# A change to a kernel

A Trainium2 kernel in raw Bass. Each change is traced through the code before it is run; then its result is given, and at the end why.

## The inputs

From the reference program:

~~~python
kernel_name = 'mk_seq_postln_d1_jaxref_r4_b829c3'
~~~

The reference program's inputs, by name, type and shape:

~~~text
L0_attn_x: float32 [8, 512, 256]
L0_attn_norm1_w: float32 [256]
L0_attn_norm1_b: float32 [256]
L0_attn_gate_w: float32 [256, 512]
L0_attn_gate_b: float32 [512]
L0_attn_state_w: float32 [256, 256]
L0_attn_state_b: float32 [256]
L0_attn_out_w: float32 [256, 256]
L0_attn_out_b: float32 [256]
L0_attn_norm2_w: float32 [256]
L0_attn_norm2_b: float32 [256]
L0_attn_mlp_w1: float32 [256, 1024]
L0_attn_mlp_b1: float32 [1024]
L0_attn_mlp_w2: float32 [1024, 256]
L0_attn_mlp_b2: float32 [256]
L0_ffn_ln_gamma: float32 [256]
L0_ffn_ln_beta: float32 [256]
L0_ffn_abel_w: float32 [256, 256]
L0_ffn_abel_b: float32 [256]
L0_ffn_moe_gate_w: float32 [256, 8]
L0_ffn_moe_gate_b: float32 [8]
L0_ffn_ew1: float32 [8, 256, 512]
L0_ffn_eb1: float32 [8, 512]
L0_ffn_ew2: float32 [8, 512, 256]
L0_ffn_eb2: float32 [8, 256]
L0_ffn_gens: float32 [3, 256, 256]
L0_ffn_gc_w: float32 [512, 1]
L0_ffn_gc_b: float32 [1]
~~~

## The kernel

This version passes the check below. Parts that the changes do not touch are left out, as marked.

~~~python
import concourse.bass as bass
from concourse import mybir
from contextlib import ExitStack
F32 = mybir.dt.float32
BF16 = mybir.dt.bfloat16
I32 = mybir.dt.int32
U32 = mybir.dt.uint32
ALU = mybir.AluOpType
ACT = mybir.ActivationFunctionType
AX = mybir.AxisListType
P = 128
BATCHES, TOKENS, D = 8, 512, 256
KC = D // P
TT = TOKENS // P
# ... lines 15 to 18 left out
FC = FE // P
# ... lines 20 to 23 left out
REGION = NTILES * P
HOME, FIRST = 2 * D, 2 * D + 2
# ... lines 26 to 32 stand in the diff
def split_product(nc, dst, lhs, rhs, terms, start=True, stop=True):
    n, last = 0, None
    total = 3 * terms
    for k in range(terms):
        for a, b in ((0, 0), (0, 1), (1, 0)):
            last = nc.tensor.matmul(dst, lhs(a, k), rhs(b, k), start=start and n == 0,
# ... lines 39 to 41 left out
GENS = 3
SQ_MAX = 20
R177 = 177.0 ** 0.5
C3 = 2.0 / 3.0
C1, C2 = C3 * (1 + R177) / 88, C3 * (1 + R177) / 352
C4 = (-271 + 29 * R177) / (315 * C3)
C5, C6 = 11 * (-1 + R177) / (1260 * C3), 11 * (-9 + R177) / (5040 * C3)
C7 = (89 - R177) / (5040 * C3 * C3)
CY2 = (857 - 58 * R177) / 630
def phase_a(nc, t, kept, scratch, added):
    (ident, gamma, beta, wdense, wtop, gate_part, tef, tile_expert, tile_row, nowhere, turnmat) = [kept[n] for n in (
        "ident", "gamma", "beta", "wdense", "wtop", "gate_part", "tef", "tile_expert", "tile_row", "nowhere", "turnmat")]
    ab_dram, abx_dram, zs_dram = scratch["abel"], scratch["abx"], scratch["zs"]
    ctx = ExitStack()
    with ctx:
        def sb(name, shape, dt=F32):
            return ctx.enter_context(nc.sbuf_tensor(name, shape, dt))
# ... lines 59 to 61 left out
        def sem(name):
            used.append(ctx.enter_context(nc.semaphore(name)))
            return used[-1]
        neg_half = sb("neg_half", [P, 2 * TT])
        eps_t = sb("eps_t", [P, TT])
        n1w, n1b = sb("n1w", [P, KC]), sb("n1b", [P, KC])
# ... lines 68 to 72 left out
        state_b_row = sb("state_b_row", [P, D])
        vectors = [(n1w, "n1w"), (n1b, "n1b"), (n2w, "n2w"), (n2b, "n2b"), (gate_b, "gate_b"),
# ... lines 75 to 82 left out
        weights = [(gate_w, "gate_w", KC, 2 * D), (state_w, "state_w", KC, D), (out_w, "out_w", KC, D),
# ... lines 84 to 87 left out
        mean_b = sb("mean_b", [P, 1])
# ... lines 89 to 101 left out
        x_in = sb("x_in", [P, 2, TT, D])
        x_ob = sb("x_ob", [P, TT, D])
        x_res = sb("x_res", [P, 2, TT, D])
        st1, mv1, rs1 = sb("st1", [P, TT, 6]), sb("mv1", [P, TT, 2]), sb("rs1", [P, TT])
# ... lines 106 to 108 left out
        z1 = sb("z1", [P, TT, D])
        xn = sb("xn", [P, KC, TOKENS])
        xn_s = sb("xn_s", [P, 2, KC, TOKENS], BF16)
# ... lines 112 to 127 left out
        MAT = GENS * KC * D
# ... lines 129 to 134 left out
        A, A2, U, L, X, aT = [shared[:, n * MAT:(n + 1) * MAT].rearrange("p (g k d) -> p g k d", g=GENS, k=KC)
                              for n in range(6)]
# ... lines 137 to 143 stand in the diff
        abx = staged[:, 0, TT * D:2 * TT * D].rearrange("p (t d) -> p t d", t=TT)
        z4T_s = staged[:, 1, TT * D:2 * TT * D].bitcast(BF16).rearrange("p (k n) -> p k n", k=2 * KC)
# ... lines 146 to 164 left out
        bank = [pb(f"bank{k}", [P, 512]) for k in range(8)]
        def token_pair(k):
            return bank[k][:, :].rearrange("p (t d) -> p t d", t=2)
        vec_in, w_head, w_tail = sem("vec_in"), sem("w_head"), sem("w_tail")
        w_in = [sem("w_in_even"), sem("w_in_odd")]
        mean_done, ident_done = sem("mean_done"), sem("ident_done")
        x_loaded = sem("x_loaded")
        st1_r, mv1_r, ve1_r, rs1_r, z1_r = [sem(n) for n in ("st1_r", "mv1_r", "ve1_r", "rs1_r", "z1_r")]
        st2_r, mv2_r, ve2_r, rs2_r, z2_r = [sem(n) for n in ("st2_r", "mv2_r", "ve2_r", "rs2_r", "z2_r")]
        st3_r, mv3_r, ve3_r, rs3_r, z4_r = [sem(n) for n in ("st3_r", "mv3_r", "ve3_r", "rs3_r", "z4_r")]
        zT_done, xn_r, xn_head, xn_tail = [sem(n) for n in ("zT_done", "xn_r", "xn_head", "xn_tail")]
        gate_done, g_r, xg_r, g_head, g_tail, gg_head, gg_tail = [sem(n) for n in (
            "gate_done", "g_r", "xg_r", "g_head", "g_tail", "gg_head", "gg_tail")]
        zz_done, az_r, rz_r, ez_r, lz_r, delta_r, decay_r = [sem(n) for n in (
            "zz_done", "az_r", "rz_r", "ez_r", "lz_r", "delta_r", "decay_r")]
# ... lines 180 to 194 left out
        lg_r, picked_r, rank_done, pos_r, first_r, home_r, seen_r, route_r = [sem(n) for n in (
            "lg_r", "picked_r", "rank_done", "pos_r", "first_r", "home_r", "seen_r", "route_r")]
# ... lines 197 to 202 stand in the diff
        LAST = BATCHES - 1
        LAG = 2
        def mat(k):
            return bank[k][:, :].rearrange("p (c d) -> p c d", c=KC)
        block = ctx.enter_context(nc.Block())
        @block.sync
        def _(sp):
            def load_x(i, par):
                wait(sp, z1_r, TT * (i - 1))
                sp.dma_start(x_in[:, par], t["x"][i].rearrange("(t p) d -> p t d", p=P)).then_inc(x_loaded, 16)
            def lay_biases(i, par):
                wait(sp, x1_r, 2 * i)
                sp.dma_start(x_ob[:, :, :], row4("out_b_row")).then_inc(ob_set, 16)
                wait(sp, v_r, 2 * (i - 1))
                sp.dma_start(x_res[:, par], row4("mlp_b2_row")).then_inc(b2_set, 16)
# ... lines 218 to 230 left out
                sp.dma_start(abx_dram[j].rearrange("(t p) d -> p t d", p=P), abx).then_inc(abx_stored, 16)
            sp.dma_start(A, t["gens"].rearrange("g (k p) n -> p g k n", p=P)).then_inc(gens_in, 16)
# ... lines 233 to 254 stand in the diff
                if i >= LAG:
                    turn_rows(i - LAG)
# ... lines 257 to 264 left out
        def _(pool):
            nc.gpsimd.memset(ident[:, :], 0.0).then_inc(ident_done, 1)
            nc.gpsimd.memset(neg_half[:, :], -0.5)
            nc.gpsimd.memset(eps_t[:, :], EPS).then_inc(ident_done, 1)
            pool.wait_ge(ident_done, 2)
            nc.gpsimd.affine_select(out=ident[:, :], in_=ident[:, :], compare_op=ALU.not_equal, fill=1.0,
                                    base=0, pattern=[[-1, P]], channel_multiplier=1).then_inc(ident_done, 1)
# ... lines 272 to 277 stand in the diff
            nc.gpsimd.memset(rows[:, :, :, HOME:ROW], 0.0)
            nc.gpsimd.memset(ones[:, :], 1.0).then_inc(const_r, 1)
# ... lines 280 to 283 left out
            for e in range(NE):
                nc.gpsimd.memset(ebase[:, e:e + 1], float(e * REGION // P)).then_inc(const_r, 1)
# ... lines 286 to 290 left out
            pool.wait_ge(fill_r, 1)
            nc.gpsimd.memset(fill[:, :, HOME:HOME + 2].bitcast(I32), NOWHERE).then_inc(fill_r, 1)
# ... lines 293 to 303 stand in the diff
                                        ve3[:, :, :].rearrange("p a t -> p (a t)"), neg_half[:, :], ALU.pow)\
                    .then_inc(rs3_r, 1)
            def add_x(i, par):
                src = t["x"][i].rearrange("(t p) d -> p t d", p=P)
                pool.wait_ge(ob_set, 16 * i + 16)
                nc.gpsimd.dma_start(x_ob[:, :, :], src, accum_op=ALU.add).then_inc(xob_r, 16)
                pool.wait_ge(b2_set, 16 * i + 16)
                nc.gpsimd.dma_start(x_res[:, par], src, accum_op=ALU.add).then_inc(xb2_r, 16)
            def add_x1(j, par):
                pool.wait_ge(x1_r, 2 * j + 2)
                pool.wait_ge(xb2_r, 16 * j + 16)
                nc.gpsimd.dma_start(x_res[:, par], x1[:, :, :], accum_op=ALU.add).then_inc(xres_r, 16)
            def send(j):
# ... lines 317 to 319 left out
                nc.gpsimd.iota(rows[:, j % 2, :, HOME:HOME + 2].bitcast(I32), [[P, TT], [0, 1]], base=j * TOKENS,
# ... lines 321 to 325 left out
                for r in range(2):
                    for n in range(TT):
                        nc.gpsimd.indirect_dma_start(
# ... lines 329 to 335 stand in the diff
                add_x(i, i % 2)
                if i < LAST:
                    rstd(mv1, ve1_r, rs1, rs1_r, mv1_r, i + 1)
                if i > 0:
                    rstd3(i - 1)
                rstd(mv2, ve2_r, rs2, rs2_r, mv2_r, i)
# ... lines 342 to 350 left out
        def _(act):
            def weight_heads(ns):
                for n in ns:
                    tile, _, k, width = weights[n]
                    act.wait_ge(w_in[n % 2], 16 * (n // 2) + 16)
                    nc.scalar.activation(tile[:, 0],
                                         staged[:, n % 2, 0:k * width].rearrange("p (k n) -> p k n", k=k),
                                         ACT.Copy).then_inc(w_head, 1)
# ... lines 359 to 390 stand in the diff
                    wait(act, g_tail if c < KC else gg_tail, i)
                    dst = g if c < KC else gg
                    nc.scalar.activation(dst[:, c % KC], bank[c][:, :], ACT.Silu,
                                         bias=gate_b[:, c:c + 1]).then_inc(g_r, 1)
                act.wait_ge(g_r, 4 * i + 4)
                wait(act, b_done, 2 * i)
                nc.scalar.activation(gg_s[:, 0], gg[:, :, :], ACT.Copy).then_inc(gg_head, 1)
            def norm2(j):
                for c in range(KC):
                    act.wait_ge(z2T_done, 2 * j + c + 1)
                    wait(act, xn2_tail, j)
                    nc.scalar.activation(xn2[:, c], bank[5 + c][:, :], ACT.Identity, bias=n2b[:, c:c + 1],
                                         scale=n2w[:, c:c + 1]).then_inc(xn2_r, 1)
            def magnitudes(i):
                act.wait_ge(zz_done, i + 1)
                wait(act, delta_r, i)
                nc.scalar.activation(az[:, :], bank[4][:, :], ACT.Abs, bias=mean_b[:, :]).then_inc(az_r, 1)
                nc.scalar.activation(rz[:, :], bank[4][:, :], ACT.Relu, bias=mean_b[:, :]).then_inc(rz_r, 1)
            def decays(i):
                nc.scalar.preload_act_table_set("natural_log_exp_and_others")
                act.wait_ge(az_r, i + 1)
                nc.scalar.activation(az[:, :], az[:, :], ACT.Exp, scale=-1.0).then_inc(ez_r, 1)
                act.wait_ge(ez_r, i + 1)
                nc.scalar.activation(az[:, :], az[:, :], ACT.Ln, bias=1.0).then_inc(lz_r, 1)
                act.wait_ge(delta_r, i + 1)
                wait(act, y_r, 2 * i)
                nc.scalar.activation(decay[:, :], delta[:, :], ACT.Exp, scale=-1.0).then_inc(decay_r, 1)
            def gelus(j, ks):
                for k in ks:
                    act.wait_ge(m_done, HC * j + k + 1)
                    wait(act, h_tail, HC * j + k + 1 - HR)
                    nc.scalar.activation(hf[:, k % HR], bank[5 + (2 + k) % 3][:, :], ACT.Gelu,
                                         bias=mlp_b1[:, k:k + 1]).then_inc(hf_r, 1)
                    act.wait_ge(hf_r, HC * j + k + 1)
                    nc.scalar.activation(h_s[:, 0, k], hf[:, k % HR], ACT.Copy).then_inc(h_head, 1)
            def us(i):
                for c in range(KC):
                    act.wait_ge(u_done, 2 * i + c + 1)
                    wait(act, q_r, 2 * i)
                    nc.scalar.activation(u[:, c], bank[c][:, :], ACT.Identity,
                                         bias=state_b[:, c:c + 1]).then_inc(u_r, 1)
            def y_heads(i):
                act.wait_ge(y_r, 2 * i + 2)
                wait(act, out_done, 2 * i)
                nc.scalar.activation(y_s[:, 0], y[:, :, :], ACT.Copy).then_inc(y_head, 1)
            def row_heads(j):
# ... lines 437 to 439 left out
                nc.scalar.activation(rows[:, j % 2, :, 0:D], z4[:, :, :], ACT.Copy).then_inc(rows_head, 1)
            def branch_gelus(j):
                wait(act, ab_stored[j % 2], 16 * (j // 2))
                wait(act, part_r, TT * (j - 1))
                wait(act, abx_r, TT * (j - 1))
# ... lines 445 to 457 stand in the diff
                    if i >= LAG:
# ... lines 459 to 469 stand in the diff
            gelus(LAST, range(0, HC // 2))
            branch_gelus(LAST - 1)
# ... lines 472 to 477 left out
        def _(dve):
# ... lines 479 to 485 left out
            def link(*ins):
                mark(*ins)
                after_mark()
            def absolute_rows(m, n):
                nc.vector.tensor_reduce(rows_sum[:, n], m.rearrange("p g k n -> p (g k) n"), AX.X, ALU.add,
# ... lines 491 to 502 stand in the diff
                    src = staged[:, n % 2, 0:k * width].rearrange("p (k n) -> p k n", k=k)
                    if name == "state_w":
                        dve.wait_ge(w_in[n % 2], 16 * (n // 2) + 16)
                        nc.vector.reduce_sum(mean_col[:, :], src, AX.X).then_inc(mean_done, 1)
                    dve.wait_ge(w_head, n + 1)
# ... lines 508 to 517 stand in the diff
            link(*[nc.vector.tensor_scalar(hits[:, n], thr[:, n], norm_all[:, n:n + 1], None, ALU.is_lt)
                   for n in range(2)])
            nc.vector.reduce_sum(hit[:, :], hits[:, :, :], AX.X).then_inc(sq_r, 1)
            dve.wait_ge(sq_r, 1)
# ... lines 522 to 552 stand in the diff
                                    1.0 / D, None, ALU.mult).then_inc(mean_done, 1)
            dve.wait_ge(mean_done, 4)
            nc.vector.tensor_copy(mean_w[:, 0], mean_full[:, :, :]).then_inc(mean_done, 1)
# ... lines 556 to 574 stand in the diff
                    nc.vector.scalar_tensor_tensor(tok_l[:, k], tok_f[:, k], gamma[:, k:k + 1], tok_h[:, k, 0:TW],
                                                   ALU.mult, ALU.subtract).then_inc(tok_r, 1)
# ... lines 577 to 580 left out
                nc.vector.tensor_tensor(tok_bf[:, :], tok_b[:, :], bank[5][0:1, 0:TW], ALU.add).then_inc(bias_r, 1)
# ... lines 582 to 584 left out
                nc.vector.tensor_tensor(tok_bl[:, :], tok_bf[:, :], bias2[0:1, 0:TW], ALU.subtract)\
                    .then_inc(bias_r, 1)
                dve.wait_ge(const_r, 4 + NE + 4)
                link(nc.vector.tensor_copy(iota8[:, :], iota8i[:, :]),
# ... lines 589 to 619 stand in the diff
                    dve.wait_ge(xob_r, 16 * j + 16)
                    wait(dve, xres_r, 16 * j)
# ... lines 622 to 624 left out
                stats(x1, st2, st2_r, mv2, mv2_r, j)
            def norm2_rows(j):
                wait(dve, z2T_done, 2 * j)
                dve.wait_ge(rs2_r, j + 1)
                normalise(z2, x1, mv2, rs2, z2_r)
            def norm2_split(j):
                dve.wait_ge(xn2_r, 2 * j + 2)
                wait(dve, m_done, HC * j)
                split(xn2_s, xn2[:, :, :], xn2_head, xn2_tail, j)
            def gates(i):
                dve.wait_ge(g_r, 4 * i + 2)
                nc.vector.tensor_tensor(g[:, :, :], g[:, :, :], xn[:, :, :], ALU.mult).then_inc(xg_r, 1)
                dve.wait_ge(xg_r, i + 1)
                wait(dve, u_done, 2 * i)
                split(g_s, g[:, :, :], g_head, g_tail, i)
            def gate_tails(i):
                dve.wait_ge(gg_head, i + 1)
                nc.vector.tensor_tensor(gg_s[:, 1], gg[:, :, :], gg_s[:, 0], ALU.subtract).then_inc(gg_tail, 1)
# ... lines 643 to 648 left out
            def gelu_tail(j, k):
                dve.wait_ge(h_head, HC * j + k + 1)
                nc.vector.tensor_tensor(h_s[:, 1, k], hf[:, k % HR], h_s[:, 0, k], ALU.subtract).then_inc(h_tail, 1)
            def scans(i):
                for c in range(KC):
                    dve.wait_ge(b_done, 2 * i + c + 1)
                    dve.wait_ge(u_r, 2 * i + c + 1)
                    nc.vector.scalar_tensor_tensor(q[:, c], bank[2 + c][:, :], state_b[:, c:c + 1], u[:, c],
                                                   ALU.add, ALU.mult).then_inc(q_r, 1)
                for c in range(KC):
                    dve.wait_ge(q_r, 2 * i + c + 1)
                    nc.vector.tensor_tensor(q[:, c], q[:, c], delta[:, :], ALU.mult).then_inc(dq_r, 1)
# ... lines 661 to 667 left out
                nc.vector.tensor_tensor(y_s[:, 1], y[:, :, :], y_s[:, 0], ALU.subtract).then_inc(y_tail, 1)
            def norm3(j, par):
# ... lines 670 to 680 left out
                nc.vector.tensor_scalar(ve3[:, 0], mv3[:, :, 1], 0.25, 0.25 * EPS, ALU.mult, ALU.add).then_inc(ve3_r, 1)
# ... lines 682 to 692 left out
            def logit_rows(j):
                for n in range(TT):
                    dve.wait_ge(gelu_r, TT * j + n + 1)
                    nc.vector.tensor_copy(logits[:, n], bank[n][:, D:TW]).then_inc(lg_r, 1)
                dve.wait_ge(lg_r, 2 * TT * j + TT)
                for n in range(TT):
                    nc.vector.tensor_tensor(logits[:, n], logits[:, n], bank[n][:, TW:TW + NE], ALU.add).then_inc(lg_r, 1)
# ... lines 700 to 741 left out
            def dots(j):
                wait(dve, part_r, TT * j)
                for n in range(TT):
                    dve.wait_ge(gelu_r, TT * j + n + 1)
                    nc.vector.scalar_tensor_tensor(scrap[:, n], abel[j % 2][:, n], 1.0, gc1_row[:, :], ALU.mult,
                                                   ALU.mult, accum_out=gate_part[:, j * TT + n:j * TT + n + 1])\
                        .then_inc(part_r, 1)
            def sums(j):
                wait(dve, abx_stored, 16 * j)
                for n in range(TT):
                    nc.vector.scalar_tensor_tensor(abx[:, n], v[:, n], rs3[:, 0, n:n + 1], abel[j % 2][:, n],
                                                   ALU.mult, ALU.add).then_inc(abx_r, 1)
            def routed(j, gj):
# ... lines 755 to 759 left out
                if j >= 0:
                    top_floats(j)
# ... lines 762 to 769 stand in the diff
                    row_tails(j)
                if i > 0:
                    norm2_split(i - 1)
                gates(i)
# ... lines 774 to 779 stand in the diff
                if j >= 0:
# ... lines 781 to 792 stand in the diff
                if i > 0:
# ... lines 794 to 846 left out
            link(nc.vector.tensor_scalar(nowhere[:, :, :], again[:, :, :], float(NOWHERE), None, ALU.mult))
# ... lines 848 to 850 left out
            link(nc.vector.tensor_scalar(wtop[:, 0], td[:, :], 1.0, None, ALU.add))
            link(nc.vector.reciprocal(wtop[:, 0], wtop[:, 0]))
            link(nc.vector.tensor_tensor(wtop[:, 1], td[:, :], wtop[:, 0], ALU.mult))
            link(nc.vector.tensor_tensor(wdense[:, :, :], oh[:, 0], over_e(wtop[:, 0]), ALU.mult),
                 nc.vector.tensor_tensor(wprod[:, :, :], oh[:, 1], over_e(wtop[:, 1]), ALU.mult))
            link(nc.vector.tensor_tensor(wdense[:, :, :], wdense[:, :, :], wprod[:, :, :], ALU.add))
        @block.tensor
        def _(pe):
            pe.wait_ge(ident_done, 3)
            def turn(src, banks, done):
                for c in range(KC):
                    for n in range(TT):
                        last = nc.tensor.transpose(bank[banks[c]][:, n * P:(n + 1) * P],
                                                   src[:, n, c * P:(c + 1) * P], ident[:, :])
                    last.then_inc(done, 1)
# ... lines 866 to 872 stand in the diff
                    if c >= KC:
                        wait(pe, x1_r, 2 * (i - 1) + c - KC + 1)
                    split_product(nc, bank[c][:, :], lambda s, k: gate_w[:, s, k, c * P:(c + 1) * P],
                                  lambda s, k: xn_s[:, s, k], KC).then_inc(gate_done, 1)
            def step_size(i):
# ... lines 878 to 880 left out
                split_product(nc, bank[4][:, :], lambda s, k: mean_w[:, s, k], lambda s, k: xn_s[:, s, k], KC)\
                    .then_inc(zz_done, 1)
            def turn2(j):
# ... lines 884 to 888 left out
                turn(z2, (5, 6), z2T_done)
# ... lines 890 to 970 left out
            def turn_mat(src, b, done):
                for m in range(KC):
                    for k in range(KC):
                        last = nc.tensor.transpose(mat(b)[:, k, m * P:(m + 1) * P], src[:, m, k * P:(k + 1) * P],
                                                   ident[:, :])
                last.then_inc(done, 1)
            def product(lhsT, rhs, b, done):
                for m in range(KC):
                    for k in range(KC):
# ... lines 980 to 986 stand in the diff
                    else:
                        pe.wait_ge(mat_r, n - GENS + s + 1)
# ... lines 989 to 1022 stand in the diff
                        branch(j, i)
                    mlp_up(i - 1, range(HC // 2, HC))
                states(i)
                if i > 0:
# ... lines 1027 to 1036 stand in the diff
            branch(LAST - 1, BATCHES)
            mlp_up(LAST, range(HC // 2, HC))
# ... lines 1039 to 1045 left out
            nc.tensor.matmul(bank[5][:, 0:NE], ones[:, :], seen[:, BATCHES % 2, :], start=True, stop=True)\
# ... lines 1047 to 1050 left out
def moe(nc, t, scratch, added, out):
    keep = ExitStack()
    with keep:
# ... lines 1054 to 1063 left out
        turnmat = ksb("turnmat", [P, KC, D])
# ... lines 1065 to 1071 left out
        neg_half = ksb("neg_half_b", [P, TT])
        eps_t = ksb("eps_t_b", [P, TT])
# ... lines 1074 to 1076 left out
def prepare(nc, t, kept):
    (ident, w1_s, w2_s, eb1, eb2r, eb2, gamma, beta, gc2_row, gc_b, neg_half, eps_t, turnmat) = [kept[n] for n in (
        "ident", "w1_s", "w2_s", "eb1", "eb2r", "eb2", "gamma", "beta", "gc2_row", "gc_b", "neg_half", "eps_t",
        "turnmat")]
    ctx = ExitStack()
    with ctx:
        def sb(name, shape, dt=F32):
            return ctx.enter_context(nc.sbuf_tensor(name, shape, dt))
        def pb(name, shape, dt=F32):
            return ctx.enter_context(nc.psum_tensor(name, shape, dt))
        def sem(name):
            return ctx.enter_context(nc.semaphore(name))
        bank = [pb(f"pbank{k}", [P, 512]) for k in range(8)]
# ... lines 1090 to 1093 left out
        vec_in = sem("p_vec_in")
# ... lines 1095 to 1100 left out
        vectors = [(eb1, "eb1"), (eb2, "eb2"), (gc2_row, "gc2_row"), (gc_b, "gc_b")]
# ... lines 1102 to 1106 left out
        def _(sp):
            def load_w1(e, par):
                wait(sp, w1_tail, KC * (e - 1))
                wait(sp, eb1_done, e - 1)
                sp.dma_start(w1_f[:, par].rearrange("p (k n) -> p k n", k=KC),
                             t["ew1"][e].rearrange("(k p) n -> p k n", p=P)).then_inc(w1_in[par], 16)
# ... lines 1113 to 1118 left out
            for tile, name in vectors:
                sp.dma_start(tile[:, :], t[name]).then_inc(vec_in, 16)
            sp.dma_start(eb2t[:, :, :], t["eb2t"].rearrange("(k p) n -> p k n", p=P)).then_inc(vec_in, 16)
# ... lines 1122 to 1125 left out
        def _(pool):
# ... lines 1127 to 1129 left out
        def _(act):
            def w1_heads(experts):
                for e in experts:
                    act.wait_ge(w1_in[e % 2], 16 * (e // 2) + 16)
                    for k in range(KC):
                        at = slice(e * (KC * FE) + k * FE, e * (KC * FE) + (k + 1) * FE)
                        nc.scalar.activation(w1_s[:, 0, at], w1_f[:, e % 2, k * FE:(k + 1) * FE], ACT.Copy,
                                             scale=gamma[:, k:k + 1]).then_inc(w1_head, 1)
# ... lines 1138 to 1145 left out
        def _(dve):
# ... lines 1147 to 1171 left out
        def _(pe):
# ... lines 1173 to 1198 left out
def experts(nc, kept, zs_dram, ys_dram):
# ... lines 1200 to 1202 left out
    with ctx:
        def sb(name, shape, dt=F32):
            return ctx.enter_context(nc.sbuf_tensor(name, shape, dt))
        def pb(name, shape, dt=F32):
            return ctx.enter_context(nc.psum_tensor(name, shape, dt))
        def sem(name):
            return ctx.enter_context(nc.semaphore(name))
# ... lines 1210 to 1235 left out
        def _(sp):
# ... lines 1237 to 1245 left out
        def _(pool):
# ... lines 1247 to 1259 left out
        def _(act):
            def gelus(q, k):
                par = k % 2
                e = act.value_load(tile_expert[0:1, bass.ds(q, 1)], min_val=0, max_val=NE - 1)
                for c in range(FC):
# ... lines 1265 to 1267 left out
                    nc.scalar.activation(hf[:, par, c], up_bank[par][c // 2][:, c % 2], ACT.Gelu,
                                         bias=eb1[:, bass.ds(e * FC + c, 1)]).then_inc(hf_r, 1)
            def results(q, k):
                par = k % 2
# ... lines 1272 to 1283 left out
        def _(dve):
# ... lines 1285 to 1298 left out
            def split_hidden(q, k):
                par = k % 2
# ... lines 1301 to 1313 left out
        def _(pe):
            def up(q, r, e):
                par = r % 2
# ... lines 1317 to 1325 left out
            def down(q, r, e):
                par = r % 2
# ... lines 1328 to 1341 left out
def combine(nc, kept, ab_dram, abx_dram, ys_dram, out):
    ident, eb2r, gc2_row, gc_b, neg_half, eps_t, wdense, wtop, gate_part = [kept[n] for n in (
# ... lines 1344 to 1346 left out
    with ctx:
        def sb(name, shape, dt=F32):
            return ctx.enter_context(nc.sbuf_tensor(name, shape, dt))
        def pb(name, shape, dt=F32):
            return ctx.enter_context(nc.psum_tensor(name, shape, dt))
        def sem(name):
            return ctx.enter_context(nc.semaphore(name))
# ... lines 1354 to 1363 left out
        st, mv, rs = sb("st_c", [P, TT, 6]), sb("mv_c", [P, 2, TT, 2]), sb("rs_c", [P, 2, TT])
# ... lines 1365 to 1397 left out
            def rstd(b):
                pool.wait_ge(mv_r, TT * b + TT)
                wait(pool, res_r, TT * (b - 1))
                nc.gpsimd.tensor_tensor(rs[:, b % 2], mv[:, b % 2, :, 1], eps_t[:, :], ALU.add).then_inc(ve_r, 1)
                pool.wait_ge(ve_r, b + 1)
                nc.gpsimd.tensor_tensor(rs[:, b % 2], rs[:, b % 2], neg_half[:, :], ALU.pow).then_inc(rs_r, 1)
# ... lines 1404 to 1420 left out
            def gates(b):
                act.wait_ge(sum_r, b + 1)
                nc.scalar.activation(gate[:, b % 2], s2[:, b % 2], ACT.Sigmoid, bias=gc_b[:, :]).then_inc(gate_r, 1)
# ... lines 1424 to 1441 left out
            def turn(b):
                wait(pe, wdT_r, b - 1)
                for n in range(TT):
                    last = nc.tensor.transpose(wdT_bank[b % 2][0:NE, n * P:(n + 1) * P], wdense[:, b * TT + n, :],
                                               ident[:, :])
                last.then_inc(wdT_done, 1)
# ... lines 1448 to 1514 left out
def kernel(**inputs):
# ... lines 1516 to 1524 left out
    L, F = "L0_attn_", "L0_ffn_"
# ... lines 1526 to 1555 left out
~~~

## The check

Each version is built for the chip and then run in the instruction-level simulator with its race detector on. The run must end, and the outputs must be finite and agree with the reference within bounds. A version can fail by a data race, a semaphore race, a deadlock, NaN or inf, wrong values, a read of memory that it has not written, or a refusal by the build. The simulator fills memory that was never written with NaN and refuses most reads of bytes that still belong to an earlier tile.

## Change 1, to the kernel above

~~~diff
--- before.py
+++ after.py
@@ -26,7 +26,6 @@
 ROW = 2 * D + 16
 TW = D + NE
 NOWHERE = 1 << 20
-WEIGHTS_AT = ((0, 1), (2, 3), (4,))
 def wait(eng, sem, value):
     if not isinstance(value, int) or value > 0:
         eng.wait_ge(sem, value)
@@ -137,7 +136,10 @@
         thr = sb("thr", [P, 2, SQ_MAX - 1])
         rows_sum, hits = sb("rows_sum", [P, 2, GENS * KC]), sb("hits", [P, 2, SQ_MAX - 1])
         norm, norm_all = sb("norm", [P, 2]), sb("norm_all", [P, 2])
-        hit, sq_f, sq_i = sb("hit", [P, 2]), sb("sq_f", [P, 3]), sb("sq_i", [P, 3], I32)
+        hit, sq_f, sq_i = sb("hit", [P, 2]), sb("sq_f", [P, 4]), sb("sq_i", [P, 4], I32)
+        coef, scaled = sb("coef", [P, 5]), sb("scaled", [P, 5])
+        COEFS = (C2 / C1, C1 / C3, C7 * C3 / C5, CY2, C3 * C5)
+        T2, QX = (C6 - C7 * C3) / (C7 * C3), C4 * C3 / CY2
         rows = sb("rows", [P, 2, TT, ROW], BF16)
         scrap = sb("scrap", [P, TT, D])
         abel = [staged[:, k, 0:TT * D].rearrange("p (t d) -> p t d", t=TT) for k in range(2)]
@@ -197,6 +199,7 @@
         gap_r, gap_exp, cnt_done = sem("gap_r"), sem("gap_exp"), sem("cnt_done")
         gens_in, thr_r, norm_r, all_norm, sq_r, mat_r, turned, aT_r, prod_done = [sem(n) for n in (
             "gens_in", "thr_r", "norm_r", "all_norm", "sq_r", "mat_r", "turned", "aT_r", "prod_done")]
+        coef_r, rhs_r = sem("coef_r"), sem("rhs_r")
         pair_turned, pair_r, pair_done, turnmat_r = [sem(n) for n in (
             "pair_turned", "pair_r", "pair_done", "turnmat_r")]
         fill_r, zs_filled = sem("fill_r"), sem("zs_filled")
@@ -233,22 +236,31 @@
             load_x(0, 0)
             for tile, name in vectors:
                 sp.dma_start(tile[:, :], t[name]).then_inc(vec_in, 16)
-            for n, (_, name, k, width) in enumerate(weights):
+            def load_weight(n):
+                _, name, k, width = weights[n]
                 wait(sp, w_tail, n - 1)
                 sp.dma_start(staged[:, n % 2, 0:k * width].rearrange("p (k n) -> p k n", k=k),
                              t[name].rearrange("(k p) n -> p k n", p=P)).then_inc(w_in[n % 2], 16)
+            load_weight(0)
+            load_weight(1)
             sp.dma_start(tok_f[:, :, 0:D], t["abel_w"].rearrange("(k p) n -> p k n", p=P)).then_inc(tok_in, 16)
             sp.dma_start(tok_f[:, :, D:TW], t["mgw"].rearrange("(k p) n -> p k n", p=P)).then_inc(tok_in, 16)
             sp.dma_start(tok_b[:, 0:D], t["abel_b"][0:1, :]).then_inc(tok_in, 16)
             sp.dma_start(tok_b[:, D:TW], t["mgb"][0:1, :]).then_inc(tok_in, 16)
+            lay_biases(0, 0)
+            load_x(1, 1)
+            load_weight(2)
             sp.wait_ge(fill_r, 2)
             for e in range(NE):
                 sp.dma_start(zs_dram[e * REGION:e * REGION + SLOT, :].rearrange("(s p) d -> p s d", p=P),
                              fill[:, :, :]).then_inc(zs_filled, 16)
+            load_weight(3)
+            load_weight(4)
             for i in range(BATCHES):
-                lay_biases(i, i % 2)
-                if i < LAST:
-                    load_x(i + 1, 1 - i % 2)
+                if i > 0:
+                    lay_biases(i, i % 2)
+                    if i < LAST:
+                        load_x(i + 1, 1 - i % 2)
                 if i == 0:
                     sp.wait_ge(bias_r, 3)
                     sp.dma_start(bias2[1:2, 0:TW], tok_bl[:, :]).then_inc(bias_set, 16)
@@ -272,6 +284,14 @@
             for k in range(SQ_MAX - 1):
                 nc.gpsimd.memset(thr[:, 0, k:k + 1], float(2 ** (k + 1))).then_inc(thr_r, 1)
                 nc.gpsimd.memset(thr[:, 1, k:k + 1], float(4 ** k)).then_inc(thr_r, 1)
+            for k, c in enumerate(COEFS):
+                nc.gpsimd.memset(coef[:, k:k + 1], float(c)).then_inc(coef_r, 1)
+            def rstd(mv, ve_r, rs, rs_r, mv_r, b):
+                pool.wait_ge(mv_r, TT * b + TT)
+                nc.gpsimd.tensor_tensor(rs[:, :], mv[:, :, 1], eps_t[:, :], ALU.add).then_inc(ve_r, 1)
+                pool.wait_ge(ve_r, b + 1)
+                nc.gpsimd.tensor_tensor(rs[:, :], rs[:, :], neg_half[:, 0:TT], ALU.pow).then_inc(rs_r, 1)
+            rstd(mv1, ve1_r, rs1, rs1_r, mv1_r, 0)
             pool.wait_ge(norm_r, 4)
             nc.gpsimd.partition_all_reduce(norm_all[:, :], norm[:, :], P, bass.bass_isa.ReduceOp.max)\
                 .then_inc(all_norm, 1)
@@ -293,11 +313,6 @@
             pool.wait_ge(const_r, 2)
             nc.gpsimd.affine_select(out=tri[:, :], in_=tri[:, :], compare_op=ALU.is_gt, fill=0.0,
                                     base=0, pattern=[[1, P]], channel_multiplier=-1).then_inc(const_r, 1)
-            def rstd(mv, ve_r, rs, rs_r, mv_r, b):
-                pool.wait_ge(mv_r, TT * b + TT)
-                nc.gpsimd.tensor_tensor(rs[:, :], mv[:, :, 1], eps_t[:, :], ALU.add).then_inc(ve_r, 1)
-                pool.wait_ge(ve_r, b + 1)
-                nc.gpsimd.tensor_tensor(rs[:, :], rs[:, :], neg_half[:, 0:TT], ALU.pow).then_inc(rs_r, 1)
             def rstd3(j):
                 pool.wait_ge(ve3_r, 2 * j + 2)
                 nc.gpsimd.tensor_tensor(rs3[:, :, :].rearrange("p a t -> p (a t)"),
@@ -329,7 +344,6 @@
                             out=zs_dram[:, :],
                             out_offset=bass.IndirectOffsetOnAxis(ap=pos[:, r, j * TT + n:j * TT + n + 1], axis=0),
                             in_=rows[:, j % 2, n, :], in_offset=None).then_inc(sent[j % 2], 16)
-            rstd(mv1, ve1_r, rs1, rs1_r, mv1_r, 0)
             for i in range(BATCHES):
                 if i > 0:
                     add_x1(i - 1, 1 - i % 2)
@@ -359,32 +373,35 @@
             def turned_copy(n, s):
                 act.wait_ge(turned, n + 1)
                 nc.scalar.activation(aT[:, s], mat(s), ACT.Copy).then_inc(aT_r, 1)
-            for r in range(3):
-                weight_heads(WEIGHTS_AT[r])
+            def norm1(i):
+                for c in range(KC):
+                    act.wait_ge(zT_done, 2 * i + c + 1)
+                    wait(act, xg_r, i)
+                    wait(act, xn_tail, i)
+                    nc.scalar.activation(xn[:, c], bank[6 + c if i == 0 else c][:, :], ACT.Identity,
+                                         bias=n1b[:, c:c + 1], scale=n1w[:, c:c + 1]).then_inc(xn_r, 1)
+            def pair_copy(n):
+                act.wait_ge(pair_turned, n + 1)
+                nc.scalar.activation(aT[:, n], mat(6), ACT.Copy).then_inc(pair_r, 1)
+            for s in range(GENS):
+                turned_copy(s, s)
+            weight_heads((0, 1))
+            for r in (1, 2):
                 for s in range(GENS):
                     turned_copy(r * GENS + s, s)
-            act.wait_ge(sq_r, 5)
+            weight_heads((2,))
+            act.wait_ge(vec_in, 16 * len(vectors))
+            norm1(0)
+            act.wait_ge(sq_r, 6)
             squarings = act.value_load(sq_i[0:1, 0:1], min_val=1, max_val=SQ_MAX)
             with act.Fori(0, squarings) as k:
                 for s in range(GENS):
                     turned_copy(k * GENS + (3 * GENS + s), s)
-            for n in range(GENS - 1):
-                act.wait_ge(pair_turned, n + 1)
-                nc.scalar.activation(aT[:, n], mat(n), ACT.Copy).then_inc(pair_r, 1)
-            act.wait_ge(vec_in, 16 * len(vectors))
-            act.wait_ge(mean_done, 5)
             def token_weights():
                 act.wait_ge(tok_in, 64)
                 for k in range(KC):
                     nc.scalar.activation(tok_h[:, k, 0:TW], tok_f[:, k], ACT.Copy, scale=gamma[:, k:k + 1])\
                         .then_inc(tok_head, 1)
-            def norm1(i):
-                for c in range(KC):
-                    act.wait_ge(zT_done, 2 * i + c + 1)
-                    wait(act, xg_r, i)
-                    wait(act, xn_tail, i)
-                    nc.scalar.activation(xn[:, c], bank[c][:, :], ACT.Identity, bias=n1b[:, c:c + 1],
-                                         scale=n1w[:, c:c + 1]).then_inc(xn_r, 1)
             def silus(i):
                 for c in range(2 * KC):
                     act.wait_ge(gate_done, 4 * i + c + 1)
@@ -445,13 +462,14 @@
                 for n in range(TT):
                     act.wait_ge(ab_done, TT * j + n + 1)
                     nc.scalar.activation(abel[j % 2][:, n], bank[n][:, 0:D], ACT.Gelu).then_inc(gelu_r, 1)
-            norm1(0)
             for i in range(BATCHES):
                 silus(i)
                 if i >= LAG:
                     row_heads(i - LAG)
                 if i > 0:
                     norm2(i - 1)
+                if i == 0:
+                    act.wait_ge(mean_done, 2)
                 magnitudes(i)
                 if i > 0:
                     gelus(i - 1, range(0, HC // 2))
@@ -459,11 +477,17 @@
                         branch_gelus(i - LAG)
                     gelus(i - 1, range(HC // 2, HC))
                 else:
+                    pair_copy(0)
                     token_weights()
+                    weight_heads((3,))
                 decays(i)
                 us(i)
+                if i == 0:
+                    pair_copy(1)
                 if i < LAST:
                     norm1(i + 1)
+                if i == 0:
+                    weight_heads((4,))
                 y_heads(i)
             row_heads(LAST - 1)
             norm2(LAST)
@@ -491,12 +515,6 @@
                                         apply_absolute_value=True).then_inc(norm_r, 1)
                 dve.wait_ge(norm_r, 2 * n + 1)
                 nc.vector.reduce_max(norm[:, n:n + 1], rows_sum[:, n], AX.X).then_inc(norm_r, 1)
-            dve.wait_ge(gens_in, 16)
-            absolute_rows(A, 0)
-            dve.wait_ge(vec_in, 16 * len(vectors))
-            nc.vector.reduce_sum(mean_b[:, :], state_b_row[:, :], AX.X).then_inc(mean_done, 1)
-            dve.wait_ge(mean_done, 1)
-            nc.vector.tensor_scalar(mean_b[:, :], mean_b[:, :], 1.0 / D, None, ALU.mult).then_inc(mean_done, 1)
             def weight_tails(ns):
                 for n in ns:
                     tile, name, k, width = weights[n]
@@ -508,10 +526,46 @@
                     nc.vector.tensor_tensor(tile[:, 1], src, tile[:, 0], ALU.subtract).then_inc(w_tail, 1)
             def stt(dst, x, c, z):
                 return nc.vector.scalar_tensor_tensor(dst, x, c, z, ALU.mult, ALU.add)
-            weight_tails(WEIGHTS_AT[0])
-            for s in range(GENS):
+            def stats(src, st, st_r, mv, mv_r, b):
+                for n in range(TT):
+                    nc.vector.bn_stats(st[:, n], src[:, n]).then_inc(st_r, 1)
+                dve.wait_ge(st_r, TT * b + TT)
+                for n in range(TT):
+                    nc.vector.bn_aggr(mv[:, n], st[:, n]).then_inc(mv_r, 1)
+            def normalise(dst, src, mv, rs, done):
+                for n in range(TT):
+                    nc.vector.tensor_scalar(dst[:, n], src[:, n], mv[:, n, 0:1], rs[:, n:n + 1],
+                                            ALU.subtract, ALU.mult).then_inc(done, 1)
+            def split(dst, src, head, tail, b):
+                nc.vector.tensor_copy(dst[:, 0], src).then_inc(head, 1)
+                dve.wait_ge(head, b + 1)
+                nc.vector.tensor_tensor(dst[:, 1], src, dst[:, 0], ALU.subtract).then_inc(tail, 1)
+            def norm1_stats(i, par):
+                dve.wait_ge(x_loaded, 16 * i + 16)
+                wait(dve, rs1_r, i)
+                stats(x_in[:, par], st1, st1_r, mv1, mv1_r, i)
+            def norm1_rows(i, par):
+                wait(dve, zT_done, 2 * i)
+                dve.wait_ge(rs1_r, i + 1)
+                normalise(z1, x_in[:, par], mv1, rs1, z1_r)
+            def norm1(i, par):
+                norm1_stats(i, par)
+                norm1_rows(i, par)
+            def norm1_split(i):
+                dve.wait_ge(xn_r, 2 * i + 2)
+                wait(dve, zz_done, i)
+                split(xn_s, xn[:, :, :], xn_head, xn_tail, i)
+            def square_copy(s):
                 dve.wait_ge(prod_done, s + 1)
-                link(nc.vector.tensor_copy(A2[:, s], mat(3 + s)))
+                nc.vector.tensor_copy(A2[:, s], mat(3 + s)).then_inc(mat_r, 1)
+            dve.wait_ge(gens_in, 16)
+            absolute_rows(A, 0)
+            norm1_stats(0, 0)
+            square_copy(0)
+            norm1_rows(0, 0)
+            square_copy(1)
+            square_copy(2)
+            dve.wait_ge(mat_r, GENS)
             absolute_rows(A2, 1)
             dve.wait_ge(thr_r, 2 * (SQ_MAX - 1))
             dve.wait_ge(all_norm, 1)
@@ -522,31 +576,45 @@
             nc.vector.scalar_tensor_tensor(sq_f[:, 0:1], hit[:, 1:2], 1.0, hit[:, 0:1], ALU.add, ALU.max)\
                 .then_inc(sq_r, 1)
             dve.wait_ge(sq_r, 2)
-            for n in range(2):
+            for n in range(3):
                 nc.vector.tensor_scalar(sq_f[:, n + 1:n + 2], sq_f[:, 0:1], -float((n + 1) * 2 ** 23),
                                         float(127 * 2 ** 23), ALU.mult, ALU.add).then_inc(sq_r, 1)
-            dve.wait_ge(sq_r, 4)
+            dve.wait_ge(sq_r, 5)
             nc.vector.tensor_copy(sq_i[:, :], sq_f[:, :]).then_inc(sq_r, 1)
-            dve.wait_ge(sq_r, 5)
+            dve.wait_ge(sq_r, 6)
+            dve.wait_ge(coef_r, len(COEFS))
+            scale = sq_i[:, 1:2].bitcast(F32)
+            link(nc.vector.tensor_scalar(scaled[:, 0:4], coef[:, 0:4], scale, None, ALU.mult),
+                 nc.vector.tensor_scalar(scaled[:, 4:5], coef[:, 4:5], sq_i[:, 3:4].bitcast(F32), None, ALU.mult))
             for s in range(GENS):
-                link(nc.vector.tensor_scalar(A[:, s], A[:, s], sq_i[:, 1:2].bitcast(F32), None, ALU.mult),
-                     nc.vector.tensor_scalar(A2[:, s], A2[:, s], sq_i[:, 2:3].bitcast(F32), None, ALU.mult))
-                link(nc.vector.tensor_scalar(U[:, s], A[:, s], C1, None, ALU.mult))
-                stt(U[:, s], A2[:, s], C2, U[:, s]).then_inc(mat_r, 1)
-            weight_tails(WEIGHTS_AT[1])
+                stt(U[:, s], A2[:, s], scaled[:, 0:1], A[:, s]).then_inc(rhs_r, 1)
+            weight_tails((0,))
             for s in range(GENS):
                 dve.wait_ge(prod_done, GENS + s + 1)
-                link(stt(L[:, s], A2[:, s], C3, mat(3 + s)),
-                     nc.vector.tensor_scalar(U[:, s], A[:, s], C5, None, ALU.mult))
-                link(stt(U[:, s], A2[:, s], C6 - C7 * C3, U[:, s]))
-                stt(U[:, s], L[:, s], C7, U[:, s]).then_inc(mat_r, 1)
-            weight_tails(WEIGHTS_AT[2])
+                stt(L[:, s], mat(3 + s), scaled[:, 1:2], A2[:, s]).then_inc(mat_r, 1)
+                dve.wait_ge(mat_r, GENS + s + 1)
+                link(stt(U[:, s], A2[:, s], T2, L[:, s]))
+                stt(U[:, s], U[:, s], scaled[:, 2:3], A[:, s]).then_inc(rhs_r, 1)
             for s in range(GENS):
-                link(stt(X[:, s], A2[:, s], CY2, A[:, s]))
-                link(stt(X[:, s], L[:, s], C4, X[:, s]))
+                link(stt(X[:, s], L[:, s], QX, A2[:, s]))
+                link(stt(X[:, s], X[:, s], scaled[:, 3:4], A[:, s]))
+                link(nc.vector.tensor_scalar(X[:, s], X[:, s], scale, None, ALU.mult))
             for s in range(GENS):
                 dve.wait_ge(prod_done, 2 * GENS + s + 1)
-                nc.vector.tensor_tensor(X[:, s], X[:, s], mat(3 + s), ALU.add).then_inc(mat_r, 1)
+                stt(X[:, s], mat(3 + s), scaled[:, 4:5], X[:, s]).then_inc(mat_r, 1)
+            norm1_split(0)
+            squarings = dve.value_load(sq_i[0:1, 0:1], min_val=1, max_val=SQ_MAX)
+            with dve.Fori(0, squarings) as k:
+                for s in range(GENS):
+                    dve.wait_ge(prod_done, k * GENS + (3 * GENS + s + 1))
+                    stt(X[:, s], X[:, s], 2.0, mat(3 + s)).then_inc(mat_r, 1)
+            dve.wait_ge(mat_r, squarings * GENS + 3 * GENS)
+            link(nc.vector.tensor_tensor(L[:, 0], X[:, 0], X[:, 1], ALU.add))
+            dve.wait_ge(vec_in, 16 * len(vectors))
+            nc.vector.reduce_sum(mean_b[:, :], state_b_row[:, :], AX.X).then_inc(mean_done, 1)
+            dve.wait_ge(mean_done, 1)
+            nc.vector.tensor_scalar(mean_b[:, :], mean_b[:, :], 1.0 / D, None, ALU.mult).then_inc(mean_done, 1)
+            weight_tails((1,))
             dve.wait_ge(mean_done, 3)
             nc.vector.tensor_scalar(mean_full[:, :, :],
                                     mean_col[:, :].rearrange("p (k a) -> p k a", a=1).to_broadcast([P, KC, P]),
@@ -556,19 +624,15 @@
             dve.wait_ge(mean_done, 5)
             nc.vector.tensor_tensor(mean_w[:, 1], mean_full[:, :, :], mean_w[:, 0], ALU.subtract)\
                 .then_inc(mean_done, 1)
-            squarings = dve.value_load(sq_i[0:1, 0:1], min_val=1, max_val=SQ_MAX)
-            with dve.Fori(0, squarings) as k:
-                for s in range(GENS):
-                    dve.wait_ge(prod_done, k * GENS + (3 * GENS + s + 1))
-                    stt(X[:, s], X[:, s], 2.0, mat(3 + s)).then_inc(mat_r, 1)
-            dve.wait_ge(mat_r, squarings * GENS + 3 * GENS)
-            link(nc.vector.tensor_tensor(L[:, 0], X[:, 0], X[:, 1], ALU.add))
-            dve.wait_ge(pair_done, 1)
-            link(nc.vector.tensor_tensor(L[:, 0], L[:, 0], mat(3 + 0), ALU.add))
-            dve.sem_inc(turnmat_r, 1)
-            link(nc.vector.tensor_tensor(L[:, 1], L[:, 0], X[:, 2], ALU.add))
-            dve.wait_ge(pair_done, 2)
-            nc.vector.tensor_tensor(turnmat[:, :, :], L[:, 1], mat(3 + 1), ALU.add).then_inc(turnmat_r, 1)
+            weight_tails((2,))
+            def pair_sum():
+                dve.wait_ge(pair_done, 1)
+                link(nc.vector.tensor_tensor(L[:, 0], L[:, 0], mat(7), ALU.add))
+                dve.sem_inc(turnmat_r, 1)
+                link(nc.vector.tensor_tensor(L[:, 1], L[:, 0], X[:, 2], ALU.add))
+            def turn_matrix():
+                dve.wait_ge(pair_done, 2)
+                nc.vector.tensor_tensor(turnmat[:, :, :], L[:, 1], mat(7), ALU.add).then_inc(turnmat_r, 1)
             def token_weights():
                 for k in range(KC):
                     dve.wait_ge(tok_head, k + 1)
@@ -589,31 +653,6 @@
                      nc.vector.tensor_copy(iota16[:, :], iota16i[:, :]),
                      nc.vector.tensor_copy(iotaq[:, :], iotaqi[:, :]),
                      nc.vector.tensor_copy(iotap[:, :], iotapi[:, :]))
-            def stats(src, st, st_r, mv, mv_r, b):
-                for n in range(TT):
-                    nc.vector.bn_stats(st[:, n], src[:, n]).then_inc(st_r, 1)
-                dve.wait_ge(st_r, TT * b + TT)
-                for n in range(TT):
-                    nc.vector.bn_aggr(mv[:, n], st[:, n]).then_inc(mv_r, 1)
-            def normalise(dst, src, mv, rs, done):
-                for n in range(TT):
-                    nc.vector.tensor_scalar(dst[:, n], src[:, n], mv[:, n, 0:1], rs[:, n:n + 1],
-                                            ALU.subtract, ALU.mult).then_inc(done, 1)
-            def split(dst, src, head, tail, b):
-                nc.vector.tensor_copy(dst[:, 0], src).then_inc(head, 1)
-                dve.wait_ge(head, b + 1)
-                nc.vector.tensor_tensor(dst[:, 1], src, dst[:, 0], ALU.subtract).then_inc(tail, 1)
-            def norm1(i, par):
-                dve.wait_ge(x_loaded, 16 * i + 16)
-                wait(dve, rs1_r, i)
-                stats(x_in[:, par], st1, st1_r, mv1, mv1_r, i)
-                wait(dve, zT_done, 2 * i)
-                dve.wait_ge(rs1_r, i + 1)
-                normalise(z1, x_in[:, par], mv1, rs1, z1_r)
-            def norm1_split(i):
-                dve.wait_ge(xn_r, 2 * i + 2)
-                wait(dve, zz_done, i)
-                split(xn_s, xn[:, :, :], xn_head, xn_tail, i)
             def norm2(j):
                 for h in range(2):
                     dve.wait_ge(out_done, 2 * j + h + 1)
@@ -762,8 +801,6 @@
                     one_hots(j)
                     dots(j)
                     picks(j)
-            norm1(0, 0)
-            norm1_split(0)
             for i in range(BATCHES):
                 j = i - LAG
                 if j >= 0:
@@ -774,6 +811,8 @@
                 gate_tails(i)
                 if i > 0:
                     routed(j, i - 1)
+                else:
+                    pair_sum()
                 deltas(i)
                 if i < LAST:
                     norm1(i + 1, 1 - i % 2)
@@ -781,12 +820,17 @@
                     sums(j)
                 if i == 0:
                     token_weights()
+                    weight_tails((3,))
                 scans(i)
+                if i == 0:
+                    turn_matrix()
                 if j >= 0:
                     places(j)
                     count_on(j)
                 if i < LAST:
                     norm1_split(i + 1)
+                if i == 0:
+                    weight_tails((4,))
                 if i > 0:
                     norm3(i - 1, 1 - i % 2)
                 norm2(i)
@@ -866,7 +910,7 @@
             def turn1(i):
                 pe.wait_ge(z1_r, TT * i + TT)
                 wait(pe, u_r, 2 * i)
-                turn(z1, (0, 1), zT_done)
+                turn(z1, (6, 7) if i == 0 else (0, 1), zT_done)
             def gates(i):
                 pe.wait_ge(xn_tail, i + 1)
                 for c in range(2 * KC):
@@ -980,7 +1024,7 @@
                         last = nc.tensor.matmul(mat(b)[:, m], lhsT[:, k, m * P:(m + 1) * P], rhs[:, k],
                                                 start=k == 0, stop=k == KC - 1)
                 last.then_inc(done, 1)
-            def exponential_round(n, lhs, rhs):
+            def exponential_round(n, lhs, rhs, paired=False):
                 for s in range(GENS):
                     if isinstance(n, int) and n == 0:
                         pe.wait_ge(gens_in, 16)
@@ -989,34 +1033,47 @@
                     turn_mat(lhs[:, s], s, turned)
                 for s in range(GENS):
                     pe.wait_ge(aT_r, n + s + 1)
+                    if paired:
+                        pe.wait_ge(rhs_r, n - GENS + s + 1)
                     product(aT[:, s], rhs[:, s], GENS + s, prod_done)
-            for r, (lhs, rhs) in enumerate(((A, A), (A2, U), (L, U))):
-                exponential_round(r * GENS, lhs, rhs)
-            pe.wait_ge(sq_r, 5)
+            def first_pair():
+                pe.wait_ge(mat_r, squarings * GENS + 3 * GENS)
+                turn_mat(X[:, 0], 6, pair_turned)
+            def first_product():
+                pe.wait_ge(pair_r, 1)
+                product(aT[:, 0], X[:, 1], 7, pair_done)
+            def second_pair():
+                pe.wait_ge(turnmat_r, 1)
+                turn_mat(L[:, 0], 6, pair_turned)
+            def second_product():
+                pe.wait_ge(pair_r, 2)
+                product(aT[:, 1], X[:, 2], 7, pair_done)
+            exponential_round(0, A, A)
+            exponential_round(GENS, A2, U, True)
+            exponential_round(2 * GENS, L, U, True)
+            turn1(0)
+            pe.wait_ge(sq_r, 6)
             squarings = pe.value_load(sq_i[0:1, 0:1], min_val=1, max_val=SQ_MAX)
             with pe.Fori(0, squarings) as k:
                 exponential_round(k * GENS + 3 * GENS, X, X)
-            pe.wait_ge(mat_r, squarings * GENS + 3 * GENS)
-            turn_mat(X[:, 0], 0, pair_turned)
-            pe.wait_ge(pair_r, 1)
-            product(aT[:, 0], X[:, 1], GENS, pair_done)
-            pe.wait_ge(turnmat_r, 1)
-            turn_mat(L[:, 0], 1, pair_turned)
-            pe.wait_ge(pair_r, 2)
-            product(aT[:, 1], X[:, 2], GENS + 1, pair_done)
-            turn1(0)
             for i in range(BATCHES):
                 j = i - LAG
                 if i == 0:
+                    pe.wait_ge(w_tail, 1)
+                gates(i)
+                if i == 0:
+                    pe.wait_ge(mean_done, 6)
+                if i == 1:
                     pe.wait_ge(turnmat_r, 2)
                     pe.wait_ge(w_tail, len(weights))
-                    pe.wait_ge(mean_done, 6)
-                gates(i)
                 if i > 0:
                     turn2(i - 1)
                 step_size(i)
                 if i == 0:
+                    first_pair()
                     token_bias()
+                    first_product()
+                    pe.wait_ge(w_tail, 2)
                 else:
                     mlp_up(i - 1, range(0, HC // 2))
                     if j >= 0:
@@ -1027,10 +1084,15 @@
                     mlp_down(i - 1, (0,))
                 if j >= 0:
                     ranks(j)
+                if i == 0:
+                    second_pair()
                 if i < LAST:
                     turn1(i + 1)
                 if i > 0:
                     mlp_down(i - 1, (1,))
+                else:
+                    second_product()
+                    pe.wait_ge(w_tail, 3)
                 project(i)
             turn2(LAST)
             mlp_up(LAST, range(0, HC // 2))
~~~

### Trace

1. Hunks in order.
- WEIGHTS_AT is removed.
- `sq_f`/`sq_i` widen to 4; `coef` and `scaled` [P,5] are new.
- New semaphores: `coef_r`, `rhs_r`.
- SP: `load_weight` is interleaved with token loads, `lay_biases(0, 0)`, `load_x(1, 1)` and the fills.
- Pool: `coef` memsets; `rstd` moves ahead of the all-reduce.
- ACT: weight heads are spread out; `norm1(0)` runs before the squarings from banks 6 and 7; `pair_copy` reads bank 6.
- DVE: batch-0 normalisation, polynomial and pair sums are rearranged.
- PE: `turn1(0)` goes to banks 6/7; the pair products go to banks 6/7 inside i = 0; the waits before `gates(0)` change.

2. Arithmetic. Is the polynomial unchanged? Take s = 2^-squarings, a = sA, a2 = s²A2.
- First U is `A2*C2/C1*s + A`, the old U divided by C1·s.
- L is `prod*(C1/C3)s + A2`, the old L over C3·s².
- Second U is `(A2*T2 + L)*(C7*C3/C5)s + A`, the old U over C5·s.
- The last product times C3·C5·s³ restores L·U. X gives C4·L + CY2·a2 + a.
All agree. `sq_i[:,3]` is (127−3·squarings)·2^23, at least 67·2^23 for 20 squarings: a normal float, exact in fp32.

3. `sq_r`: hit 1, maximum 2, three scales 3 to 5, integer copy 6. All three engines wait for 6. `coef` is written by five Pool memsets, closed by `dve.wait_ge(coef_r, len(COEFS))`.

4. Early rounds.
- `square_copy` raises `mat_r` to 3; PE's n = 3 round waits s+1 for the transposes and `rhs_r` s+1 for U.
- L raises it to 4..6, matching the n = 6 round; `rhs_r` reaches 4..6.
- U is rewritten only after `dve.wait_ge(prod_done, GENS + s + 1)`, so PE has finished reading it.
- X raises `mat_r` to 7..9, which the first loop round (n = 9) waits for.
Banks 3 to 5 are therefore rewritten only after DVE's previous-round reads, up to and including the loop.

5. Could the interleaving deadlock?
- Load 2 waits `w_tail` 1, given by `weight_tails((0,))`, which needs `w_head` 1; ACT produces it after round 0.
- Load 3 waits `w_tail` 2, given after the squarings; load 4 waits 3, given by `weight_tails((2,))`, whose head precedes `norm1(0)` on ACT.
- Pool's early `rstd` needs `mv1_r` 4, produced by `norm1_stats(0, 0)` before DVE waits on `all_norm`; DVE's `norm1_rows` then gets `rs1_r` 1.
- PE reaches `first_pair` after `step_size(0)`; ACT reaches `pair_copy(0)` after `magnitudes(0)`; DVE reaches `pair_sum` after `gate_tails(0)`.
No cycle shows. The waits of `token_bias`, which now precedes `first_product`, are left out, so that place is not decided.

6. `x_loaded`: `load_x(1, 1)` now issues early, and DVE waits 16 for batch 0. Could increments of load 1 help meet it? The Trainium skill warns that two DMAs in flight on one semaphore can do this. In the removed order, load 1 had no wait on load 0 either (`z1_r` value 0), so this exposure is not created by the change, though the distance shrinks. How the simulator counts is not shown; it remains a secondary risk.

7. `mean_done`: 1 and 2 for `mean_b`, 3 in `weight_tails((1,))`, 4 to 6 for the matrix. All are raised by the in-order DVE. ACT waits 2, and its bank 4 read also waits for `zz_done`. PE waits 6 before `step_size(0)`. The counts hold.

8. Banks 6 and 7. `turn1(0)` writes them and ACT `norm1(0)` reads them, raising `xn_r` to 2. DVE's split follows, `xn_tail` 1. PE's `gates(0)` waits `xn_tail` 1, so `first_pair` overwrites bank 6 and `first_product` bank 7 afterwards. Bank 6's second use follows `turnmat_r` 1, after `pair_r` 1. Bank 7's second product follows DVE's `pair_sum` read by the same `turnmat_r`. At i = 1 `turnmat_r` 2 precedes `turn2(0)`. These close.

9. Banks 0 to 3 in `gates(0)`. The removed block held `pe.wait_ge(mat_r, squarings * GENS + 3 * GENS)` and then `turnmat_r` 2 before `gates(0)`. In the new text the `mat_r` wait sits in `first_pair`, after `gates(0)` and `step_size(0)`. What does PE have before `gates(0)`? Only `pe.wait_ge(w_tail, 1)` and `pe.wait_ge(xn_tail, i + 1)`. Both come from DVE instructions placed before `with dve.Fori(0, squarings)`, so neither says anything about the loop.

10. Run the last squaring round with squarings = 1: n = 9. PE waits `mat_r` 7, 8, 9 (old X), turns into banks 0 to 2, waits `aT_r` 10, 11, 12, and multiplies into banks 3, 4, 5, raising `prod_done` to 10, 11, 12. DVE waits `prod_done` 10 and reads bank 3 in `stt(X[:, s], X[:, s], 2.0, mat(3 + s)).then_inc(mat_r, 1)`, raising `mat_r` to 10. No PE wait inside the loop asks for 10; a further round would. With more squarings it is the same for the final round.

11. Then `gates(0)`, c = 0..3, writes `bank[c]`. Banks 0, 1, 2 are safe: ACT's copies out of them were awaited through `aT_r`. For c = 3 PE writes all of bank 3. The guard `wait(pe, x1_r, 2 * (i - 1) + c - KC + 1)` is 0 for c = 3 and i = 0, so `wait` emits nothing. `mean_done` 6, which does follow the loop on DVE, is waited on only after `gates(0)`. It covers bank 4 in `step_size` and bank 5 in `token_bias`, but not bank 3.

12. Could another engine carry the order? ACT's increments that PE sees in the loop (`aT_r`) each wait for `turned`, from PE itself; ACT waits for no `mat_r`. SP and Pool give PE nothing here. Hence DVE's last read of bank 3 and PE's c = 3 matmuls are unordered. Two later products and three gate chunks usually separate them in time, but distance is not an order. The Trainium skill's PSUM page asks for semaphore guarding by bank and quadrant, since the hardware does not arbitrate.

13. Remaining places. Weight availability: gates wait `w_tail` 1, the state stage 2, `project(0)` 3, the rest 5 at i = 1. Aliases of `shared`, whose X, L and aT now live into iteration 0, are in left-out lines. Operands of the new `stt` calls have one PSUM input each at most, which is legal.

14. Weighing. The unordered pair on bank 3 exists on every run, for any squaring count, and is met in `gates(0)` before any later doubtful place. The shared `x_loaded` count and the unseen `token_bias` waits are lesser. The forecast is a data race: PE writing bank 3 in `gates(0)` against DVE's last squaring read. It would escape only if the detector looked at overlap in time alone.

Verdict before the run: it fails with a data race (chance of passing: 17 in 100).

### Result

The version failed with a semaphore race.

~~~text
SemaphoreRace: SP (I-73) increments semaphore 112:x_loaded from 16 to 32 and is not ordered after DVE (I-1555)'s wait for it >= 16, which can be met by SP (I-53) (incremented it to 16) and also by this update: on hardware the wait may pass after either.
~~~

## Trying a fix

The message says that the increment of `x_loaded` from 16 to 32 (SP I-73, `load_x(1, 1)`) can help meet the wait for 16 of DVE I-1555 in `norm1_stats(0, 0)`, meant for `load_x(0, 0)` (SP I-53). Change 1 moved `load_x(1, 1)` up: between the two loads SP now meets no wait that takes effect, since `z1_r` 0 and `w_tail` -1 and 0 emit nothing. Previously SP had passed `w_tail` waits up to 3 first. Step 6 called this only secondary. A repair can order load 1 after the DVE wait or after load 0's increments. `load_weight(2)` waits for `w_tail` 1, which DVE raises after `norm1_stats(0, 0)`, so load 1 belongs behind it. A second missing order, bank 3 in steps 9 to 12, is mended by moving the `mat_r` wait before `gates(0)`.

~~~diff
--- before.py
+++ after.py
@@ -249,6 +249,6 @@
             sp.dma_start(tok_b[:, D:TW], t["mgb"][0:1, :]).then_inc(tok_in, 16)
             lay_biases(0, 0)
+            load_weight(2)
             load_x(1, 1)
-            load_weight(2)
             sp.wait_ge(fill_r, 2)
             for e in range(NE):
@@ -1038,5 +1038,4 @@
                     product(aT[:, s], rhs[:, s], GENS + s, prod_done)
             def first_pair():
-                pe.wait_ge(mat_r, squarings * GENS + 3 * GENS)
                 turn_mat(X[:, 0], 6, pair_turned)
             def first_product():
@@ -1060,4 +1059,5 @@
                 j = i - LAG
                 if i == 0:
+                    pe.wait_ge(mat_r, squarings * GENS + 3 * GENS)
                     pe.wait_ge(w_tail, 1)
                 gates(i)
~~~

Load 1 now follows `w_tail` 1, hence DVE's wait, and PE writes bank 3 only after the last squaring read. No new cycle shows: `w_tail` 1 precedes the squarings, batch 1 is needed only inside iteration 0, and DVE's loop needs nothing from `gates(0)`. `first_pair` keeps its order behind the moved wait. The main risk is a second fault in left-out lines, such as the aliases of `shared` or the banks of `project(0)`. Chance of passing: 64 in 100.

The patched version passed the check.

The run confirms that the version passes with both moves; it was not run on a chip. Moving `load_x(1, 1)` cures the fault: no later load on `x_loaded` can now rise before DVE's wait. It gives up issuing load 1 ahead of weight 2. An SP wait for `x_loaded` 16 before load 1 would also do. The move of the `mat_r` wait was not tested alone, so it is not proven necessary.

## Why change 1 failed

A wait for at least 16 tells nothing about which load gave the count. A later increment is safe when it is ordered after that wait, or after the increments that the wait counted; load 1 was ordered after neither. The Trainium skill's DMA page gives the reason: two DMAs in flight on one semaphore can fill each other's count. A chip could thus read `x_in[:, 0]` before load 0 has fully landed (not run).

In the first kernel load 1 followed SP's wait for `w_tail` 3, hence the landing of weights 0 to 2. Those were queued on SP behind load 0 and, like it, spread 128 partitions over the engines. By the same page a semaphore increment lands only after every earlier write of its engine. So load 0's increments had landed before load 1 was issued, which is the second kind of safe order.

The trace in hindsight. Step 6 had the right pair and warning, then played it down: "this exposure is not created by the change". It compared only load 1's own waits and missed the `w_tail` waits that SP passed before it in the removed order. The diff moves both ends: SP issues load 1 before weight 2, and DVE's wait for 16 moves from after the squarings to the front. Asking which event follows DVE's wait, or load 0's landing, and precedes load 1 gives none. Step 14 then ranked it as lesser, although it is met earlier than bank 3, and so forecast a data race where the run reported a semaphore race.

The bank 3 finding of steps 9 to 12 stands on the code: no PE wait follows DVE's last squaring read before `gates(0)`. No run shows it: the failing run reported only the semaphore race. The patched version does not have it, because the `mat_r` wait now stands before `gates(0)`.

To carry over. When a DMA is hoisted, or the wait on its shared semaphore is moved forward, check that each later increment of that semaphore is ordered after the consumer's wait for the earlier count, or after the increments which that wait counted. Zero-valued guards such as `wait(sp, z1_r, 0)` order nothing.
